# Conditional residual block: gated pooling, biased attention, expert feed-forward

A Trainium2 kernel in raw Bass, and a series of changes to it. Each change is traced through the code, then its result is given.

The kernel handles 8 blocks of 512 tokens: softmax-weighted pooling, 16-head attention with a bias, and a feed-forward part whose low-rank and output weights are chosen per row. Each engine has its own instruction queue, and block n's attention overlaps block n - 1's feed-forward, with the first and last steps unrolled around a `Fori` loop. TensorE writes eight single-bank PSUM tensors, which ScalarE and VectorE read back; GpSimd subtracts score maxima and prepares row weights in SBUF. Large products are split into high and low parts held as `F32R`. Counting semaphores, with thresholds computed from the block and group index, order every hand-over and every reuse of a buffer.

## The inputs

The reference program's inputs, by name, type and shape:

~~~text
x: float32 [128, 32, 128]
itok_B_0_2: int32 [128]
itok_Sx32_0_1023: int32 [32, 32]
condB_uprev: float32 [128]
itok_B_0_7: int32 [128]
itok_B_0_15: int32 [128]
mask_SxS_bk0: bool [32, 32]
mask_Sx32_bk1: bool [32, 32]
L0_cond_W1: float32 [128, 32]
L0_cond_b1: float32 [32]
L0_cond_v: float32 [32]
L1_cond_Wq: float32 [128, 128]
L1_cond_bq: float32 [128]
L1_cond_Wk: float32 [128, 128]
L1_cond_bk: float32 [128]
L1_cond_Wv: float32 [128, 128]
L1_cond_bv: float32 [128]
L1_cond_Wo: float32 [128, 128]
L1_cond_bo: float32 [128]
L2_cond_wi: float32 [512, 128]
L2_cond_wo: float32 [128, 512]
L2_cond_common_wi_a: float32 [16, 128]
L2_cond_common_wi_b: float32 [512, 16]
L2_cond_common_wo_a: float32 [16, 512]
L2_cond_common_wo_b: float32 [128, 16]
L2_cond_experts_wi_a: float32 [8, 16, 128]
L2_cond_experts_wi_b: float32 [8, 512, 16]
L2_cond_experts_wo_a: float32 [8, 16, 512]
L2_cond_experts_wo_b: float32 [8, 128, 16]
L3_cond_fc1_w: float32 [512, 128]
L3_cond_fc1_b: float32 [512]
L3_cond_fc2_w: float32 [96, 512]
L3_cond_fc2_b: float32 [96]
L3_cond_experts_w: float32 [16, 32, 512]
L3_cond_experts_b: float32 [16, 32]
~~~

## The kernel

This version passes the check below. Parts that the changes do not touch are left out, as marked.

~~~python
from contextlib import ExitStack
import concourse.bass as bass
from concourse import mybir
F32 = mybir.dt.float32
F32R = mybir.dt.float32r
I32 = mybir.dt.int32
U8 = mybir.dt.uint8
ALU = mybir.AluOpType
ACT = mybir.ActivationFunctionType
AX = mybir.AxisListType
P = 128
B = 128
S = 32
D = 128
Q4 = P // S
G = 4
TOK = G * P
NBLK = B * S // TOK
ROWS = G * Q4
TILES = B // Q4
A0 = 32
TH = 3
H = 16
DH = D // H
HG = 4
H4 = H // HG
F = 512
FC = F // P
RANK = 16
E2 = 8
E3 = 16
PART = 32
SHARED = D - PART
SCALE = DH ** -0.5
NEG = -1e30
LAM_MAX, LAM_RATE, ALPHA = 10.0, 5.0, 2.0
# ... lines 37 to 40 left out
R_IA, R_IB, R_OA, R_OB, R_FB, R_END = 0, D, D + F, D + 2 * F, 2 * D + 2 * F, 3 * D + 2 * F
# ... lines 42 to 44 left out
EARLY = W_END + R_END + I_END
DMA_ROWS = [r for r in range(ROWS) if r % Q4 != Q4 - 1]
def cond_resid_kernel(nc, xt, xn, ints, bools, cols, attn_w, rank_w, ffn_w, fc2t, e3t, out):
    with ExitStack() as ctx:
        def sb(name, shape, dt=F32):
            return ctx.enter_context(nc.sbuf_tensor(name, shape, dt))
        def bank(name):
            return ctx.enter_context(nc.psum_tensor(name, [P, 512], F32))
        def sem(name):
            return ctx.enter_context(nc.semaphore(name))
# ... lines 55 to 71 left out
        def parts(name, shape):
            return sb(name + "_h", shape, F32R), sb(name + "_l", shape, F32R)
# ... lines 74 to 118 left out
        x2T = sb("x2T", [D, TOK])
        x2p = parts("x2", [D, TOK])
        lowm = sb("lowm", [P, TOK])
        lowp = parts("lowp", [P, TOK])
        outn = lowm[:, :].rearrange("p (g d) -> p g d", g=G)
        x3T = sb("x3T", [D, TOK])
        x3p = parts("x3", [D, TOK])
        x3bn = sb("x3bn", [P, 2, TOK])
        x3b, x3n = (x3bn[:, k, :] for k in range(2))
        btmp = x3bn[:, :, :].rearrange("p k (t s) -> p (k t) s", s=S)
        hT = sb("hT", [P, FC, TOK])
        hid = sb("hid", [P, FC, TOK])
        rw = sb("rw", [P, ROWS, FC, D])
        o_s = sb("o_s", [P, G, D])
        pA0, pA1, pS0, pS1, pV, pB0, pB1, pB2 = (
            bank(n) for n in ("pA0", "pA1", "pS0", "pS1", "pV", "pB0", "pB1", "pB2"))
        pS = [pS0, pS1]
        GIN = [pB1, pB2, pS0, pS1]
        WOUT = [[pB1, pA0, pB0, pB2], [pB1, pS0, pB0, pB2]]
        ld_cols, ld_ints, ld_bools, ld_scorer, ld_w1 = (
            sem("ld_cols"), sem("ld_ints"), sem("ld_bools"), sem("ld_scorer"), sem("ld_w1"))
        ld_attn, ld_rank, ld_ffn, ld_rw = sem("ld_attn"), sem("ld_rank"), sem("ld_ffn"), sem("ld_rw")
        ld_xT, ld_xN, st_out = sem("ld_xT"), sem("ld_xN"), sem("st_out")
        prep = sem("prep")
        w_high, w_low = sem("w_high"), sem("w_low")
        prep_act, prep_pe, prep_pool = sem("prep_act"), sem("prep_pe"), sem("prep_pool")
        ids_sb = sem("ids_sb")
        tables, vblk_sb, busy_sb = sem("tables"), sem("vblk_sb"), sem("busy_sb")
        h_ps, th_sb, s_ps = sem("h_ps"), sem("th_sb"), sem("s_ps")
        l0_step, l0_exp, spread_sb, pool_ps, x1_sb = (
            sem("l0_step"), sem("l0_exp"), sem("spread_sb"), sem("pool_ps"), sem("x1_sb"))
        q_ps, k_ps, v_ps = sem("q_ps"), sem("k_ps"), sem("v_ps")
        bqk_sb, q_sb, k_sb, v_sb = sem("bqk_sb"), sem("q_sb"), sem("k_sb"), sem("v_sb")
# ... lines 152 to 165 left out
        def at(eng, s, value):
            if isinstance(value, int) and value <= 0:
                return
            eng.wait_ge(s, value)
        N_FFN, N_RW = 2, 1 + FC
        PREP_VEC = [0]
        def bias_steps(first, last):
            n = last - first
            def by_token(x):
                return x[:, :].unsqueeze(1).to_broadcast([P, n, S])
            def by_tile(x):
                return x[:, first:last].unsqueeze(2).to_broadcast([P, n, S])
# ... lines 178 to 182 left out
        def _(sp):
            def load_xT(i):
                at(sp, x1_sb, i)
                sp.dma_start(xT[:, :], xt[i]).then_inc(ld_xT, 16)
            def load_xN(i):
                at(sp, pool_ps, i)
                sp.dma_start(xN[:, :, :], xn[i]).then_inc(ld_xN, 16)
            def load_x(i):
                load_xT(i)
                load_xN(i)
            def store(i):
                at(sp, res_sb, i + 1)
                sp.dma_start(out[i], o_s[:, :, :]).then_inc(st_out, 16)
# ... lines 196 to 234 left out
        def _(pool):
            ids_made = [0]
            def step(ins):
                ids_made[0] += 1
                ins.then_inc(ids_sb, 1)
                pool.wait_ge(ids_sb, ids_made[0])
            def wrap(col, width, n):
                x, t = intf[:, col:col + width], under[:, 0:width]
                step(pool.tensor_scalar(t, x, 0.0, float(n), ALU.is_lt, ALU.mult))
                step(pool.tensor_tensor(x, x, t, ALU.add))
                step(pool.tensor_scalar(x, x, 0.0, float(n - 1), ALU.max, ALU.min))
# ... lines 246 to 269 left out
            def third_layer_ids():
                wrap(I_E3, B, E3)
                step(pool.tensor_scalar(oh3[:, :], intf[0:E3 + 1, I_E3:I_E3 + B], cols_s[0:E3 + 1, C_E3:C_E3 + 1],
                                        None, ALU.is_equal))
                assert ids_made[0] == IDS_OH3
            def second_layer_ids():
                wrap(I_E2, B, E2)
                step(pool.tensor_copy(e2i[:, :], intf[:, I_E2:I_E2 + B]))
            def later_ids():
                step(pool.tensor_scalar(oh2[:, :], intf[:, I_E2:I_E2 + B], cols_s[:, C_E2:C_E2 + 1], ALPHA,
                                        ALU.is_equal, ALU.mult))
                step(pool.tensor_copy(e3i[:, :], intf[:, I_E3:I_E3 + B]))
                assert ids_made[0] == IDS_END
            def values_home():
                pool.memset(vb[:, :, :, :, :], 0.0).then_inc(prep_pool, 1)
                pool.wait_ge(prep_pool, 1)
                for q in range(Q4):
                    pool.memset(vb[S * q:S * q + S, :, :, q, DH:DH + 1], 1.0).then_inc(prep_pool, 1)
                pool.wait_ge(prep_pool, 1 + Q4)
            values_home()
            scorer_blocks()
            indices()
            strength()
            third_layer_ids()
            second_layer_ids()
            def subtract_max(i, g):
                at(pool, mx_sb, G * i + g + 1)
                pool.tensor_tensor(sc[:, g % 2, :, :], sc[:, g % 2, :, :],
                                   rmax[:, g % 2, :].unsqueeze(2).to_broadcast([P, H, S]),
                                   ALU.subtract).then_inc(sub_sb, 1)
            def biased_x3(i):
                at(pool, x3_sb, 2 * i + 1)
                at(pool, x3t_ps, i)
                pool.tensor_tensor(x3b[:, :].rearrange("p (r s) -> p r s", s=S),
                                   x3T[:, :].rearrange("p (r s) -> p r s", s=S),
                                   fbias[:, bass.ds(ROWS * i, ROWS)].unsqueeze(2).to_broadcast([P, ROWS, S]),
                                   ALU.add).then_inc(x3b_sb, 1)
            def expert_weights(i, part):
                if isinstance(i, int) and i == NBLK - 1:
                    pool.wait_ge(row_ps, part + 1)
                elif part == 0:
                    at(pool, fin_ps, i + 1)
                for r in range(Q4 * part, Q4 * part + Q4):
                    e = pool.value_load(e3i[0:1, bass.ds(ROWS * i + r, 1)], min_val=0, max_val=E3 - 1)
                    pool.tensor_copy(rw[:, r, :, SHARED:D],
                                     e3t_s[:, bass.ds(e, 1), :, :].rearrange("p o c n -> p (o c) n"))\
                        .then_inc(rw_sb, 1)
# ... lines 317 to 323 left out
            def weight_lows(to, first, width, n):
                at(pool, w_high, n)
                pool.tensor_tensor(ffn_p[1][:, to:to + width], ffn_s[:, first:first + width],
                                   ffn_p[0][:, to:to + width], ALU.subtract).then_inc(w_low, 1)
            halves = cols_s[:, C_HEAD:C_HEAD + H4].rearrange("p (k o) -> p k o", k=2)
            pool.tensor_tensor(emask[:, :], halves[:, :, 0], halves[:, :, 1], ALU.add).then_inc(bpair_sb, 1)
            pool.wait_ge(bpair_sb, 1)
            pool.tensor_tensor(emask[:, :], emask[:, :], emask[:, :], ALU.add).then_inc(bpair_sb, 1)
            subtract_max(0, 0)
            subtract_max(0, 1)
# ... lines 334 to 338 left out
            weight_lows(N_EIA, W_EIA, P + F, 1)
            subtract_max(0, 2)
            weight_lows(N_FC1, W_FC1, F, 2)
            subtract_max(0, 3)
            weight_lows(N_I, W_I, F, 3)
            def step_of(n):
                at(pool, x3b_sb, n - 1)
                if isinstance(n, int) and n == 1:
                    pool.wait_ge(weff_sb, E2)
                    pool.wait_ge(w_low, 3)
                out_weights(n - 1)
                if isinstance(n, int) and n == 1:
                    pool.wait_ge(ld_rw, 16 * N_RW)
                subtract_max(n, 0)
                subtract_max(n, 1)
                expert_weights(n - 1, 0)
                subtract_max(n, 2)
                expert_weights(n - 1, 1)
                subtract_max(n, 3)
                expert_weights(n - 1, 2)
                expert_weights(n - 1, 3)
                biased_x3(n - 1)
            step_of(1)
            with pool.Fori(2, NBLK) as n:
                step_of(n)
            out_weights(NBLK - 1)
            for part in range(G):
                expert_weights(NBLK - 1, part)
            biased_x3(NBLK - 1)
        @block.scalar
        def _(act):
# ... lines 370 to 372 left out
            act.wait_ge(ld_cols, 16)
            act.activation(lam[:, :], cols_s[:, C_U:C_U + TILES], ACT.Exp, scale=-LAM_RATE).then_inc(prep_act, 1)
            def tanh(i):
                at(act, h_ps, i + 1)
                act.activation(th[:, :], pV[:, 0:P], ACT.Tanh, bias=scorer_s[:, 0:1]).then_inc(th_sb, 1)
            def l0_exps(i):
                at(act, l0_step, L0_STEPS * i + 3)
                act.activation(l0e[:, :, :], l0s[:, :, :], ACT.Exp).then_inc(l0_exp, 1)
            def spread_weights(i):
                at(act, l0_step, L0_STEPS * (i + 1))
                at(act, pool_ps, i)
                for q in range(Q4):
                    k = slice(S * q, S * q + S)
                    act.activation(poolP[k, :, k], poolT[k, :, :], ACT.Copy).then_inc(spread_sb, 1)
            def queries(i):
                at(act, q_ps, i + 1)
                at(act, sc_ps, HG * i)
                act.activation(qT[:, :], pA1[:, :], ACT.Identity, bias=bqk[:, 0:1]).then_inc(q_sb, 1)
            def values(i):
                at(act, v_ps, i + 1)
                for q in range(Q4):
                    part = slice(S * q, S * q + S)
                    act.activation(vb[part, :, :, q, 0:DH].rearrange("p g h d -> p (g h) d"),
                                   pV[part, :].rearrange("p (n d) -> p n d", d=DH), ACT.Copy).then_inc(v_sb, 1)
            def exps(i, g):
                t = G * i + g
                at(act, sub_sb, t + 1)
                at(act, pt_sb, t - 1)
                act.activation(ex[:, g % 2, :, :], sc[:, g % 2, :, :], ACT.Exp).then_inc(ex_sb, 1)
            def relu(i, c):
                at(act, hid_ps, FC * i + c + 1)
                act.activation(hid[:, c, :], [pB1, pB2, pB0, pB1][c][:, :], ACT.Relu).then_inc(hid_sb, 1)
            def gelu(i, c):
                at(act, g_ps, FC * i + c + 1)
                act.activation(hT[:, c, :], GIN[c][:, :], ACT.Gelu,
                               bias=cols_s[:, C_FC1B + c:C_FC1B + c + 1]).then_inc(g_sb, 1)
            def out_rows(i):
                at(act, out_ps, G * (i + 1))
                act.activation(outn[:, :, :].rearrange("p g d -> p (g d)"), pB2[:, :], ACT.Copy).then_inc(outn_sb, 1)
            def out_factor():
                act.wait_ge(aT_ps, 1)
                act.activation(aT[:, :], pA1[:, :], ACT.Copy).then_inc(aT_sb, 1)
            def expert_out(half, j):
                act.wait_ge(weff_ps, Q4 * half + j + 1)
                act.activation(weff[:, 2 * j:2 * j + 2, 2 * half:2 * half + 2, :].rearrange("p k c d -> p c k d"),
                               WOUT[half][j][:, :].rearrange("p (c k d) -> p c k d", c=2, k=2),
                               ACT.Copy).then_inc(weff_sb, 1)
            def x2_high(i):
                at(act, x2_sb, i + 1)
                act.activation(x2p[0][:, :], x2T[:, :], ACT.Copy).then_inc(x2h_sb, 1)
            def table(n, function):
                at(act, tables, 2 * n - (2 if function is ACT.Exp else 1))
                act.activation(spare[:, :], cols_s[:, C_IOTA:C_IOTA + 1], function).then_inc(tables, 1)
            def weight_highs(to, first, width):
                act.activation(ffn_p[0][:, to:to + width], ffn_s[:, first:first + width], ACT.Copy).then_inc(w_high, 1)
            def token_major(i, ps=pB0):
                at(act, x3t_ps, i + 1)
                act.activation(x3n[:, :], ps[:, :], ACT.Copy).then_inc(x3n_sb, 1)
            def next_x():
                act.wait_ge(x1_sb, 1)
                act.dma_start(xT[:, :], xt[1]).then_inc(ld_xT, 16)
                act.wait_ge(pool_ps, 1)
                act.dma_start(xN[:, :, :], xn[1]).then_inc(ld_xN, 16)
            for hg in range(HG):
                k = slice(S * hg, S * hg + S)
                act.activation(bqk[k, :], cols_s[k, C_BQ:C_BK + HG].rearrange("p (b a) -> p a b", b=2)[:, hg, :],
                               ACT.Copy).then_inc(bqk_sb, 1)
            act.wait_ge(ld_scorer, 32)
            tanh(0)
            l0_exps(0)
            act.wait_ge(busy_sb, 2)
            spread_weights(0)
            act.wait_ge(prep, P_COUNT)
            act.activation(ltab[:, :], ctab[:, :], ACT.Ln).then_inc(prep_act, 1)
            next_x()
            act.wait_ge(bqk_sb, HG)
            queries(0)
            act.activation(spare[:, :], cols_s[:, C_IOTA:C_IOTA + 1], ACT.Exp).then_inc(prep_act, 1)
            act.wait_ge(prep_act, 3)
            act.wait_ge(prep_pool, 1 + Q4)
            values(0)
            act.wait_ge(ld_ffn, 16 * N_FFN)
            weight_highs(N_EIA, W_EIA, P + F)
            exps(0, 0)
# ... lines 457 to 474 left out
            x2_high(0)
            def step_of(n, last, next_block=True):
                queries(n)
                table(n, ACT.Exp)
# ... lines 479 to 513 left out
        def _(pe):
            mm = pe.matmul
            def keep_busy(n, ps, w):
                for _ in range(n):
                    mm(ps[:, :], w[:, 0:P], w[:, 0:TOK], start=True, stop=True)
            def scorer_in(i):
                at(pe, ld_xT, 16 * (i + 1))
                at(pe, x2_sb, i - 1)
                rows = xT[:, :].rearrange("p (g q s) -> p g q s", g=G, q=Q4)
                for q in range(Q4):
                    last = mm(pV[S * q:S * q + S, 0:P], w1_s[:, 0:A0], rows[:, :, q, :], start=True, stop=True)
                last.then_inc(h_ps, 1)
            def scorer_out(i):
                at(pe, th_sb, i + 1)
                at(pe, q_sb, i)
                mm(pA1[:, 0:P], vblk[:, :], th[:, :], start=True, stop=True).then_inc(s_ps, 1)
            def pooling(i):
                at(pe, ld_xN, 16 * (i + 1))
                at(pe, spread_sb, Q4 * (i + 1))
                at(pe, k_sb, i)
                for g in range(G):
                    last = mm(pA0[:, P * g:P * g + P], xN[:, g, :], poolP[:, g, :], start=True, stop=True)
                last.then_inc(pool_ps, 1)
            def project(i, ps, w, done):
                at(pe, x1_sb, i + 1)
                mm(ps[:, :], w[:, :], x1T[:, :], start=True, stop=True).then_inc(done, 1)
            def queries(i):
                project(i, pA1, wq_s, q_ps)
            def keys(i):
                project(i, pA0, wk_s, k_ps)
            def values(i):
                at(pe, th_sb, (1 if i == 0 else min(i + 2, NBLK)) if isinstance(i, int) else i + 2)
                for g in range(G):
                    last = mm(pV[:, P * g:P * g + P], x1T[:, P * g:P * g + P], wv_s[:, :], start=True, stop=True)
                last.then_inc(v_ps, 1)
            def by_head(ps):
                return ps[:, :].rearrange("p (h g t) -> p h g t", h=H4, g=G)
# ... lines 551 to 567 left out
            def weigh(i, hg):
                at(pe, pt_sb, HG * i + hg + 1)
                if hg == 0:
                    at(pe, v_sb, Q4 * (i + 1))
                if hg == 2:
                    at(pe, on_sb, HG * i + 2)
                w = Q4 * (DH + 1)
                for g in range(G):
                    for h4 in range(H4):
                        at_col = (hg % 2) * G * w + g * w
                        last = mm(pV[S * h4:S * h4 + S, at_col:at_col + w], pt[:, hg % 2, G * h4 + g, :],
                                  vb[:, g, H4 * hg + h4, :, :], start=True, stop=True)
                last.then_inc(pv_ps, 1)
            def attn_out(i):
                at(pe, o_sb, i + 1)
                mm(pV[:, :], wo_s[:, :], oT[:, :, :], start=True, stop=True).then_inc(wo_ps, 1)
            def parts3(ps, w, x, start, stop, low=None):
                mm(ps, w[0], x[0], start=start, stop=False)
                mm(ps, w[1], x[0], start=False, stop=False)
                if low is not None:
                    at(pe, *low)
                return mm(ps, w[0], x[1], start=False, stop=stop)
            def weight(first, c=0):
                return [w[:, first + P * c:first + P * c + P] for w in ffn_p]
            def chunk(pair, c):
                return [w[:, c, :] for w in pair]
            def whole(pair):
                return [w[:, :] for w in pair]
            HID = [pB1, pB2, pB0, pB1]
            def low(i):
                at(pe, x2h_sb, i + 1)
                at(pe, x3_sb, 2 * i - 1)
                parts3(pB0[:, :], weight(N_EIA), whole(x2p), True, True, (x2l_sb, i + 1)).then_inc(low_ps, 1)
            def hidden(i, c):
                if c == 1:
                    at(pe, res_sb, i - 1 if isinstance(i, int) and i == NBLK - 1 else i)
                if c == 2:
                    at(pe, x3n_sb, i - 1 if isinstance(i, int) and i == NBLK - 1 else i)
                if c == 3:
                    at(pe, hid_sb, FC * i + 1)
                parts3(HID[c][:, :], weight(N_I, c), whole(x2p), True, False)
            def hidden_expert(i, c):
                at(pe, low_sb, 2 * (i + 1))
                parts3(HID[c][:, :], weight(N_EIB, c), whole(lowp), False, True, (lowl_sb, i + 1)).then_inc(hid_ps, 1)
            def out_rows(i):
                at(pe, hid_sb, FC * (i + 1))
                for g in range(G):
                    at(pe, rwo_sb[g], 16 * len(DMA_ROWS) // G * (i + 1))
                    at(pe, rwp_sb, G * i + g + 1)
                    for c in range(FC):
                        for q in range(Q4):
                            tok = slice(P * g + S * q, P * g + S * q + S)
                            last = mm(pB2[S * q:S * q + S, P * g:P * g + P], hid[:, c, tok],
                                      rwo[:, Q4 * g + q, c, :], start=(c == 0), stop=(c == FC - 1))
                    last.then_inc(out_ps, 1)
            def out_turn(i):
                at(pe, outn_sb, i + 1)
                for g in range(G):
                    last = pe.transpose(pB0[:, P * g:P * g + P], outn[:, g, :], ident[:, :])
                last.then_inc(outT_ps, 1)
            def out_factor():
                pe.wait_ge(ld_ffn, 16 * N_FFN)
                pe.wait_ge(q_sb, 1)
                for c in range(FC):
                    last = pe.transpose(pA1[:, P * c:P * c + P], ffn_s[:, W_EOA + P * c:W_EOA + P * c + P],
                                        ident[:, :])
                last.then_inc(aT_ps, 1)
            def base_out(half, j):
                if half == 0 and j == 0:
                    pe.wait_ge(prep, P_WO)
                if half == 0 and j == 1:
# ... lines 639 to 664 left out
            def fc1(i):
# ... lines 666 to 673 left out
                for c in range(FC - 1):
                    mm(GIN[c][:, :], weight(N_FC1, c)[0], x3p[1][:, :], start=False, stop=True).then_inc(g_ps, 1)
                parts3(GIN[FC - 1][:, :], weight(N_FC1, FC - 1), whole(x3p), True, True).then_inc(g_ps, 1)
            def token_major(i, ps=pB0):
                at(pe, x3b_sb, i + 1)
                if not (isinstance(i, int) and i >= NBLK - 2):
                    at(pe, low_sb, 2 * (i + 2) - 1)
                for g in range(G):
                    last = pe.transpose(ps[:, P * g:P * g + P], x3b[:, P * g:P * g + P], ident[:, :])
                last.then_inc(x3t_ps, 1)
            def final(i, g, ps=pB2):
                if g == 0:
                    at(pe, rw_sb, ROWS * (i + 1))
                    at(pe, g_sb, FC * (i + 1))
                for c in range(FC):
                    for q in range(Q4):
                        tok = slice(P * g + S * q, P * g + S * q + S)
                        last = mm(ps[S * q:S * q + S, P * g:P * g + P], hT[:, c, tok],
                                  rw[:, Q4 * g + q, c, :], start=(c == 0), stop=(c == FC - 1))
                if ps is not pB2:
                    last.then_inc(row_ps, 1)
                elif g == G - 1:
                    last.then_inc(fin_ps, 1)
            LAST = [pV, pA1, pA0, pB1]
# ... lines 698 to 710 left out
            def factor(first, width):
                return rank_s[0:RANK, first:first + width]
            def prepare_wi():
                mm(pB0[:, :], factor(R_IA, D), factor(R_IB, F), start=True, stop=True).then_inc(prep_pe, 1)
            def prepare_wo():
                for c in range(FC):
                    last = mm(pB1[:, P * c:P * c + P], factor(R_OA + P * c, P), factor(R_OB, D), start=True, stop=True)
                last.then_inc(prep_pe, 1)
                mm(pB2[:, 0:1], wo_s[:, :], cols_s[:, C_BV:C_BV + 1], start=True, stop=True).then_inc(prep_pe, 1)
            def prepare_last_bias():
                pe.wait_ge(ids_sb, IDS_OH3)
                mm(pB2[:, P:P + B], rank_s[:, R_FB:R_END], oh3[:, :], start=True, stop=True).then_inc(prep_pe, 1)
            pe.wait_ge(busy_sb, 1)
            keep_busy(9, pS0, x2p[0])
            pe.wait_ge(ld_w1, 16)
            pe.sem_inc(fin_ps, 1)
            scorer_in(0)
            keep_busy(2, pS0, x2p[0])
            pe.wait_ge(vblk_sb, 1 + Q4)
            scorer_out(0)
            keep_busy(14, pS0, x2p[0])
            pooling(0)
            keep_busy(2, pS0, x2p[0])
            pe.wait_ge(ld_attn, 16)
            keys(0)
            queries(0)
            values(0)
            pe.wait_ge(ld_rank, 16)
            pe.wait_ge(ld_cols, 16)
            prepare_wo()
            keep_busy(3, pS0, x2p[0])
            scores(0, 0)
            keep_busy(3, pA0, x2p[0])
            prepare_wi()
            prepare_last_bias()
            keep_busy(4, pA0, x2p[0])
            scores(0, 1)
            keep_busy(3, pA0, x2p[0])
            base_out(0, 0)
            out_factor()
# ... lines 751 to 774 left out
            def step_of(n, last, next_block=True):
# ... lines 776 to 792 left out
                if next_block:
                    scorer_out(n + 1)
                if last is not None:
                    final(last, 2)
                scores(n, 0)
                if last is not None:
                    final(last, 3)
                values(n)
                if last is not None:
                    hidden(n - 1, 0)
                    hidden_expert(n - 1, 0)
                scores(n, 1)
                hidden(n - 1, 1)
                hidden_expert(n - 1, 1)
                weigh(n, 0)
                hidden(n - 1, 2)
                hidden_expert(n - 1, 2)
                weigh(n, 1)
                hidden(n - 1, 3)
                hidden_expert(n - 1, 3)
                weigh(n, 2)
                out_rows(n - 1)
                weigh(n, 3)
                if next_block:
                    pooling(n + 1)
                out_turn(n - 1)
                attn_out(n)
                fc1(n - 1)
            step_of(1, None)
            with pe.Fori(2, NBLK - 1) as n:
                step_of(n, n - 2)
            step_of(NBLK - 1, NBLK - 3, False)
            low(NBLK - 1)
            final(NBLK - 2, 0, pA0)
            final(NBLK - 2, 1, pA0)
            for c in range(FC):
                hidden(NBLK - 1, c)
                hidden_expert(NBLK - 1, c)
            final(NBLK - 2, 2, pA0)
            out_rows(NBLK - 1)
            final(NBLK - 2, 3, pA0)
            out_turn(NBLK - 1)
            token_major(NBLK - 2, pA1)
            keep_busy(2, pS0, ffn_p[0])
            fc1(NBLK - 1)
            token_major(NBLK - 1, pB0)
            final_by_chunk(NBLK - 1)
        @block.vector
        def _(dve):
            tt, ts, stt = dve.tensor_tensor, dve.tensor_scalar, dve.scalar_tensor_tensor
            def step(ins):
                PREP_VEC[0] += 1
                ins.then_inc(prep, 1)
                dve.wait_ge(prep, PREP_VEC[0])
            def prepare_pooling():
                dve.wait_ge(ld_ints, 16)
                step(dve.tensor_copy(intf[:, :], ints_s[:, :]))
                assert PREP_VEC[0] == P_INTS
                step(ts(cnt[:, :], intf[:, I_TYPE:I_TYPE + TILES], 0.0, None, ALU.is_equal))
                step(stt(neg_c[:, :], intf[:, I_TYPE:I_TYPE + TILES], 1.0, cnt[:, :], ALU.is_equal, ALU.subtract))
                dve.wait_ge(ld_cols, 16)
                mask_tokens(0, TILES)
                count_tokens(0, G)
            def mask_tokens(first, last):
                n = last - first
                step(tt(masked[:, first:last, :], cols_s[:, C_SIGN:C_SIGN + S].unsqueeze(1).to_broadcast([P, n, S]),
                        neg_c[:, first:last].unsqueeze(2).to_broadcast([P, n, S]), ALU.is_equal))
            def count_tokens(first, last):
                c = cnt[:, first:last]
                step(dve.tensor_reduce(c, masked[:, first:last, :], AX.X, ALU.add))
                step(ts(c, c, -1.0, float(S), ALU.mult, ALU.add))
            def prepare_hits():
                dve.wait_ge(ids_sb, IDS_IDX)
                step(tt(hits[:, :, :], idxm[:, :].unsqueeze(1).to_broadcast([P, S, S]),
                        cols_s[:, C_IOTA:C_IOTA + S].unsqueeze(2).to_broadcast([P, S, S]), ALU.is_equal))
            def prepare_counts():
                step(dve.tensor_reduce(ntab[:, :], hits[:, :, :], AX.X, ALU.add))
                step(ts(ctab[:, :], ntab[:, :], 1.0, None, ALU.max))
                assert PREP_VEC[0] == P_COUNT
                step(ts(ztab[:, :], ntab[:, :], -0.5, -2 * NEG, ALU.add, ALU.mult))
                step(ts(ntab[:, :], mk[:, 0:S], -1.0, None, ALU.add))
            def prepare_bias():
                dve.wait_ge(prep_act, 2)
                dve.wait_ge(ids_sb, IDS_LAM)
                step(tt(ltab[:, :], ltab[:, :], ztab[:, :], ALU.min))
                for args in bias_steps(0, G):
                    step(tt(*args))
            def later_bias(first, last):
                for args in bias_steps(first, last):
                    step(tt(*args))
            def prepare_product(first, ps, n):
                dve.wait_ge(prep_pe, n)
                dve.wait_ge(ld_ffn, 16 * N_FFN)
                w = ffn_s[:, first:first + F]
                step(stt(w, ps[:, :], ALPHA, w, ALU.mult, ALU.add))
            def prepare_biases():
                dve.wait_ge(prep_pe, 4)
                step(tt(bo_eff[:, :], pB2[:, 0:1], cols_s[:, C_BO:C_BO + 1], ALU.add))
                step(dve.tensor_copy(fbias[:, :], pB2[:, P:P + B]))
                assert PREP_VEC[0] == P_FBIAS
            def pool_weights(i, part):
                n = L0_STEPS * i
                if part == 0:
                    at(dve, s_ps, i + 1)
                    stt(l0s[:, :, :], masked[:, bass.ds(G * i, G), :], NEG,
                        pA1[:, 0:P].rearrange("p (g l) -> p g l", g=G), ALU.mult, ALU.add).then_inc(l0_step, 1)
                    at(dve, l0_step, n + 1)
                    dve.tensor_reduce(l0m[:, :], l0s[:, :, :], AX.X, ALU.max).then_inc(l0_step, 1)
                    at(dve, l0_step, n + 2)
                    tt(l0s[:, :, :], l0s[:, :, :], l0m[:, :].unsqueeze(2).to_broadcast([P, G, S]),
                       ALU.subtract).then_inc(l0_step, 1)
                    return
                at(dve, l0_exp, i + 1)
                dve.tensor_reduce(l0d[:, :], l0e[:, :, :], AX.X, ALU.add).then_inc(l0_step, 1)
                at(dve, l0_step, n + 4)
                tt(l0r[:, :], l0d[:, :], cnt[:, bass.ds(G * i, G)], ALU.mult).then_inc(l0_step, 1)
                at(dve, l0_step, n + 5)
                dve.reciprocal(l0c[:, :], l0r[:, :]).then_inc(l0_step, 1)
                at(dve, l0_step, n + 6)
                tt(l0e[:, :, :], l0e[:, :, :], l0c[:, :].unsqueeze(2).to_broadcast([P, G, S]),
                   ALU.mult).then_inc(l0_step, 1)
                at(dve, l0_step, n + 7)
                at(dve, spread_sb, Q4 * i)
                dve.transpose(poolT[:, :, :], l0e[:, :, :]).then_inc(l0_step, 1)
            def x1(i):
                at(dve, pool_ps, i + 1)
                at(dve, x2_sb, i)
                tt(x1T[:, :], pA0[:, :], xT[:, :], ALU.add).then_inc(x1_sb, 1)
            def keys(i):
                at(dve, k_ps, i + 1)
                stt(kb[:, :, :], pA0[:, :].unsqueeze(1).to_broadcast([P, H4, TOK]), bqk[:, 1:2],
                    cols_s[:, C_HEAD:C_HEAD + H4].unsqueeze(2).to_broadcast([P, H4, TOK]),
                    ALU.add, ALU.mult).then_inc(k_sb, 1)
            def score_max(i, g):
                t = G * i + g
                at(dve, sc_ps, t + 1)
                at(dve, ex_sb, t - 1)
                stt(sc[:, g % 2, :, :].rearrange("p (h g) t -> p h (g t)", h=H4),
                    pS[g % 2][:, :].rearrange("p (h t) -> p h t", h=H4), SCALE,
                    bias[:, bass.ds(G * i, G), :].rearrange("p (o g) t -> p o (g t)", o=1).to_broadcast([P, H4, P]),
                    ALU.mult, ALU.add).then_inc(sc_sb, 1)
                at(dve, sc_sb, t + 1)
                dve.tensor_reduce(rmax[:, g % 2, :], sc[:, g % 2, :, :], AX.X, ALU.max).then_inc(mx_sb, 1)
            def turn(i, g):
                t = G * i + g
                at(dve, ex_sb, t + 1)
                at(dve, pv_ps, t - 1)
                dve.transpose(pt[:, g % 2, :, :], ex[:, g % 2, :, :]).then_inc(pt_sb, 1)
            def normalise(i, pair):
                n = G // 2 * i + pair
                at(dve, pv_ps, 2 * n + 2)
                sums = pV[:, 0:2 * H * (DH + 1)].rearrange("p (n d) -> p n d", d=DH + 1)
                dve.reciprocal(rc[:, :, :, :].rearrange("p u g q -> p (u g q)"), sums[:, :, DH]).then_inc(rc_sb, 1)
                at(dve, rc_sb, n + 1)
                for u in range(2):
                    tt(on[:, :, :, 2 * pair + u, :],
                       sums[:, H * u:H * u + H, 0:DH].rearrange("p (g q) d -> p g q d", q=Q4),
                       rc[:, u, :, :].unsqueeze(3).to_broadcast([P, G, Q4, DH]), ALU.mult).then_inc(on_sb, 1)
                if pair == 0:
                    return
                at(dve, on_sb, 2 * n + 2)
                dve.transpose(oT[:, :, :], on[:, :, :, :, :].rearrange("p g q a d -> p g (q a d)")).then_inc(o_sb, 1)
            def x2(i):
                at(dve, wo_ps, i + 1)
                stt(x2T[:, :], pV[:, :], bo_eff[:, 0:1], x1T[:, :], ALU.add, ALU.add).then_inc(x2_sb, 1)
            def x2_low(i):
                at(dve, x2h_sb, i + 1)
                tt(x2p[1][:, :], x2T[:, :], x2p[0][:, :], ALU.subtract).then_inc(x2l_sb, 1)
            def rows_of(x, i):
                return x[:, bass.ds(ROWS * i, ROWS)].unsqueeze(2).to_broadcast([P, ROWS, S])
            def by_row(x):
                return x[:, :].rearrange("p (r s) -> p r s", s=S)
            def mask_low(i):
                at(dve, low_ps, i + 1)
                tt(by_row(lowm), by_row(pB0), rows_of(oh2, i), ALU.mult).then_inc(low_sb, 1)
                at(dve, low_sb, 2 * i + 1)
                dve.tensor_copy(lowp[0][:, :], lowm[:, :]).then_inc(low_sb, 1)
                at(dve, low_sb, 2 * i + 2)
                tt(lowp[1][:, :], lowm[:, :], lowp[0][:, :], ALU.subtract).then_inc(lowl_sb, 1)
            def x3(i):
                at(dve, outT_ps, i + 1)
                tt(x3T[:, :], pB0[:, :], x2T[:, :], ALU.add).then_inc(x3_sb, 1)
                at(dve, x3_sb, 2 * i + 1)
                dve.tensor_copy(x3p[0][:, :], x3T[:, :]).then_inc(x3_sb, 1)
                at(dve, x3_sb, 2 * i + 2)
                tt(x3p[1][:, :], x3T[:, :], x3p[0][:, :], ALU.subtract).then_inc(x3l_sb, 1)
            def result(i):
                at(dve, fin_ps, i + 2)
                at(dve, x3n_sb, i + 1)
                at(dve, st_out, 16 * (i + 1))
                tt(o_s[:, :, :].rearrange("p g d -> p (g d)"), pB2[:, :], x3n[:, :], ALU.add).then_inc(res_sb, 1)
            dve.memset(x2p[0][:, :].bitcast(F32), 1.0).then_inc(busy_sb, 1)
            dve.memset(poolP[:, :, :], 0.0).then_inc(busy_sb, 1)
            dve.wait_ge(busy_sb, 2)
            def result_from(i, ps):
                at(dve, x3n_sb, i + 1)
                at(dve, st_out, 16 * (i + 1))
                tt(o_s[:, :, :].rearrange("p g d -> p (g d)"), ps[:, :], x3n[:, :], ALU.add).then_inc(res_sb, 1)
            def result_of_group(g):
                at(dve, end_ps, g + 1)
                if g == 0:
                    at(dve, x3n_sb, NBLK)
                    at(dve, st_out, 16 * NBLK)
                tt(o_s[:, g, :], [pV, pA1, pA0, pB1][g][:, 0:P], x3n[:, P * g:P * g + P], ALU.add).then_inc(end_sb, 1)
            prepare_pooling()
            pool_weights(0, 0)
            pool_weights(0, 1)
            x1(0)
            prepare_hits()
            prepare_counts()
            dve.wait_ge(bqk_sb, HG)
            keys(0)
            prepare_bias()
            score_max(0, 0)
            score_max(0, 1)
            prepare_product(W_O, pB1, 1)
            assert PREP_VEC[0] == P_WO
            turn(0, 0)
            score_max(0, 2)
            prepare_product(W_I, pB0, 3)
            assert PREP_VEC[0] == P_PRODUCTS
            prepare_biases()
            turn(0, 1)
            score_max(0, 3)
            count_tokens(G, TILES)
            pool_weights(1, 0)
            turn(0, 2)
            normalise(0, 0)
            pool_weights(1, 1)
            turn(0, 3)
            normalise(0, 1)
            later_bias(G, 2 * G)
            x2(0)
            x1(1)
            x2_low(0)
            def step_of(n, last, next_block=True):
                if last is not None:
                    x2_low(n - 1)
                if last is None:
                    dve.wait_ge(ids_sb, IDS_END)
                mask_low(n - 1)
                keys(n)
                if next_block:
                    pool_weights(n + 1, 0)
                score_max(n, 0)
                score_max(n, 1)
                if last is not None:
                    result(last)
                turn(n, 0)
                score_max(n, 2)
                turn(n, 1)
                score_max(n, 3)
                turn(n, 2)
                normalise(n, 0)
                if next_block:
                    pool_weights(n + 1, 1)
                if last is None:
                    later_bias(2 * G, TILES)
                turn(n, 3)
                normalise(n, 1)
                x3(n - 1)
                x2(n)
                if next_block:
                    x1(n + 1)
            step_of(1, None)
            with dve.Fori(2, NBLK - 1) as n:
                step_of(n, n - 2)
# ... lines 1060 to 1063 left out
            dve.wait_ge(row_ps, G)
            result_from(NBLK - 2, pA0)
            for g in range(G):
                result_of_group(g)
IDS_IDX = 7
IDS_LAM = 11
IDS_OH3 = 15
IDS_END = 21
P_INTS = 1
P_COUNT = 9
P_WO = 16
P_PRODUCTS = 17
P_FBIAS = 19
L0_STEPS = 8
def kernel(**inputs):
# ... lines 1079 to 1082 left out
    def ca(x):
        return np.ascontiguousarray(x)
    def quads(x):
        return np.tile(x, (Q4, 1))
    def by_tile(x):
        return np.repeat(x.reshape(TILES, Q4).T, S, axis=0)
# ... lines 1089 to 1110 left out
    cols[0:TH * A0, C_B1] = np.tile(a["L0_cond_b1"], TH)
    cols[0:TH * A0, C_V:C_V + P] = np.tile(a["L0_cond_v"][:, None], (TH, P))
    cols[:, C_IDENT:C_END] = np.eye(P)
    attn_w = np.concatenate([np.tile(a["L0_cond_W1"], (1, TH)), a["L1_cond_Wq"].T, a["L1_cond_Wk"].T,
# ... lines 1115 to 1139 left out
    for name in arrays:
        arrays[name] = ca(arrays[name])
        args[name] = nc.dram_tensor(name + "_dram", arrays[name].shape, mybir.dt.from_np(arrays[name].dtype),
                                    kind="ExternalInput").ap()
    out = nc.dram_tensor("out_dram", (NBLK, P, G, D), F32, kind="ExternalOutput").ap()
# ... lines 1145 to 1149 left out
~~~

## The check

Each version is built for the chip and then run in the instruction-level simulator with its race detector on. The run must end, and the outputs must be finite and agree with the reference within bounds. A version can fail by a data race (a PSUM bank conflict among them), a semaphore race, a deadlock, NaN or inf, wrong values, a read of memory that it has not written, or a refusal by the build. The simulator fills memory that was never written with NaN and refuses most reads of bytes that still belong to an earlier tile.

## Change 1, to the kernel above

~~~diff
--- before.py
+++ after.py
@@ -130,8 +130,9 @@
         hid = sb("hid", [P, FC, TOK])
         rw = sb("rw", [P, ROWS, FC, D])
         o_s = sb("o_s", [P, G, D])
-        pA0, pA1, pS0, pS1, pV, pB0, pB1, pB2 = (
-            bank(n) for n in ("pA0", "pA1", "pS0", "pS1", "pV", "pB0", "pB1", "pB2"))
+        pooled = ctx.enter_context(nc.psum_tensor("pooled", [P, Q4, 512], F32))
+        pA0, pA1, pS0, pS1 = (pooled[:, q, :] for q in range(Q4))
+        pV, pB0, pB1, pB2 = (bank(n) for n in ("pV", "pB0", "pB1", "pB2"))
         pS = [pS0, pS1]
         GIN = [pB1, pB2, pS0, pS1]
         WOUT = [[pB1, pA0, pB0, pB2], [pB1, pS0, pB0, pB2]]
@@ -298,7 +299,7 @@
                                    rmax[:, g % 2, :].unsqueeze(2).to_broadcast([P, H, S]),
                                    ALU.subtract).then_inc(sub_sb, 1)
             def biased_x3(i):
-                at(pool, x3_sb, 2 * i + 1)
+                at(pool, x3l_sb, i + 1)
                 at(pool, x3t_ps, i)
                 pool.tensor_tensor(x3b[:, :].rearrange("p (r s) -> p r s", s=S),
                                    x3T[:, :].rearrange("p (r s) -> p r s", s=S),
@@ -353,8 +354,8 @@
                 subtract_max(n, 1)
                 expert_weights(n - 1, 0)
                 subtract_max(n, 2)
+                subtract_max(n, 3)
                 expert_weights(n - 1, 1)
-                subtract_max(n, 3)
                 expert_weights(n - 1, 2)
                 expert_weights(n - 1, 3)
                 biased_x3(n - 1)
@@ -441,7 +442,6 @@
             tanh(0)
             l0_exps(0)
             act.wait_ge(busy_sb, 2)
-            spread_weights(0)
             act.wait_ge(prep, P_COUNT)
             act.activation(ltab[:, :], ctab[:, :], ACT.Ln).then_inc(prep_act, 1)
             next_x()
@@ -527,9 +527,17 @@
                 at(pe, th_sb, i + 1)
                 at(pe, q_sb, i)
                 mm(pA1[:, 0:P], vblk[:, :], th[:, :], start=True, stop=True).then_inc(s_ps, 1)
+            def first_pooling():
+                pe.wait_ge(ld_xN, 16)
+                pe.wait_ge(l0_step, L0_STEPS)
+                for g in range(G):
+                    for q in range(Q4):
+                        k = slice(S * q, S * q + S)
+                        last = mm(pooled[:, q, S * g:S * g + S], xN[k, g, :], poolT[k, g, :], start=True, stop=True)
+                last.then_inc(pool_ps, 1)
             def pooling(i):
                 at(pe, ld_xN, 16 * (i + 1))
-                at(pe, spread_sb, Q4 * (i + 1))
+                at(pe, spread_sb, Q4 * i)
                 at(pe, k_sb, i)
                 for g in range(G):
                     last = mm(pA0[:, P * g:P * g + P], xN[:, g, :], poolP[:, g, :], start=True, stop=True)
@@ -609,12 +617,13 @@
             def hidden_expert(i, c):
                 at(pe, low_sb, 2 * (i + 1))
                 parts3(HID[c][:, :], weight(N_EIB, c), whole(lowp), False, True, (lowl_sb, i + 1)).then_inc(hid_ps, 1)
-            def out_rows(i):
-                at(pe, hid_sb, FC * (i + 1))
-                for g in range(G):
+            def out_rows(i, *groups):
+                for g in groups:
                     at(pe, rwo_sb[g], 16 * len(DMA_ROWS) // G * (i + 1))
                     at(pe, rwp_sb, G * i + g + 1)
                     for c in range(FC):
+                        if g == 0 and c in (0, FC - 1):
+                            at(pe, hid_sb, FC * i + max(c, FC - 2) + 1)
                         for q in range(Q4):
                             tok = slice(P * g + S * q, P * g + S * q + S)
                             last = mm(pB2[S * q:S * q + S, P * g:P * g + P], hid[:, c, tok],
@@ -728,9 +737,9 @@
             keep_busy(2, pS0, x2p[0])
             pe.wait_ge(vblk_sb, 1 + Q4)
             scorer_out(0)
-            keep_busy(14, pS0, x2p[0])
-            pooling(0)
-            keep_busy(2, pS0, x2p[0])
+            keep_busy(12, pS0, x2p[0])
+            first_pooling()
+            keep_busy(2, pV, x2p[0])
             pe.wait_ge(ld_attn, 16)
             keys(0)
             queries(0)
@@ -810,9 +819,11 @@
                 weigh(n, 1)
                 hidden(n - 1, 3)
                 hidden_expert(n - 1, 3)
+                out_rows(n - 1, 0)
                 weigh(n, 2)
-                out_rows(n - 1)
+                out_rows(n - 1, 1, 2)
                 weigh(n, 3)
+                out_rows(n - 1, 3)
                 if next_block:
                     pooling(n + 1)
                 out_turn(n - 1)
@@ -829,7 +840,7 @@
                 hidden(NBLK - 1, c)
                 hidden_expert(NBLK - 1, c)
             final(NBLK - 2, 2, pA0)
-            out_rows(NBLK - 1)
+            out_rows(NBLK - 1, *range(G))
             final(NBLK - 2, 3, pA0)
             out_turn(NBLK - 1)
             token_major(NBLK - 2, pA1)
@@ -912,12 +923,17 @@
                 tt(l0e[:, :, :], l0e[:, :, :], l0c[:, :].unsqueeze(2).to_broadcast([P, G, S]),
                    ALU.mult).then_inc(l0_step, 1)
                 at(dve, l0_step, n + 7)
-                at(dve, spread_sb, Q4 * i)
+                at(dve, spread_sb, Q4 * (i - 1))
                 dve.transpose(poolT[:, :, :], l0e[:, :, :]).then_inc(l0_step, 1)
             def x1(i):
                 at(dve, pool_ps, i + 1)
                 at(dve, x2_sb, i)
                 tt(x1T[:, :], pA0[:, :], xT[:, :], ALU.add).then_inc(x1_sb, 1)
+            def first_x1():
+                dve.wait_ge(pool_ps, 1)
+                by_slot = lambda x: x[:, :].rearrange("p (g q s) -> p q g s", g=G, q=Q4)
+                tt(by_slot(x1T), pooled[:, :, 0:P].rearrange("p q (g s) -> p q g s", g=G), by_slot(xT),
+                   ALU.add).then_inc(x1_sb, 1)
             def keys(i):
                 at(dve, k_ps, i + 1)
                 stt(kb[:, :, :], pA0[:, :].unsqueeze(1).to_broadcast([P, H4, TOK]), bqk[:, 1:2],
@@ -997,8 +1013,8 @@
             prepare_pooling()
             pool_weights(0, 0)
             pool_weights(0, 1)
-            x1(0)
             prepare_hits()
+            first_x1()
             prepare_counts()
             dve.wait_ge(bqk_sb, HG)
             keys(0)
@@ -1014,7 +1030,7 @@
             prepare_biases()
             turn(0, 1)
             score_max(0, 3)
-            count_tokens(G, TILES)
+            count_tokens(G, 2 * G)
             pool_weights(1, 0)
             turn(0, 2)
             normalise(0, 0)
@@ -1044,6 +1060,8 @@
                 score_max(n, 3)
                 turn(n, 2)
                 normalise(n, 0)
+                if last is None:
+                    count_tokens(2 * G, TILES)
                 if next_block:
                     pool_weights(n + 1, 1)
                 if last is None:
~~~

The change runs block 0's pooling as per-quadrant matmuls into one four-bank `pooled` tensor without `spread_weights(0)`, splits `out_rows` by group, divides `count_tokens`, and reorders Pool work. Two things are to be checked: whether the new `spread_sb` thresholds order every access to `poolT` and `poolP`, and whether the `hid_sb` waits in `out_rows` cover each `hid` chunk and the reuse of `pB2`.

Each call of `spread_weights(i)` adds 4 to `spread_sb`; without block 0's call the total after block i is 4·i. `pooling(i)` waits for `Q4 * i`, all four copies of its own block. The transpose into `poolT` waits for `Q4 * (i - 1)`, the previous block's reads. For block 1 that is no wait, but the earlier reader is `first_pooling`, and `first_x1` has already passed `dve.wait_ge(pool_ps, 1)`. That count sits on the last of 16 matmuls, which complete in program order (the Trainium skill, "TensorE: Matmul & The Clock Gate"). `spread_weights` overwrites `poolP` only after `at(act, pool_ps, i)`. Every access is ordered. The `pooled` banks are safe too: `first_pooling` waits for `l0_step` at 8, past the read of `pA1`, each row quadrant has its own bank, and PE next writes these banks after `keys(0)` has waited for `x1_sb`.

Group 0 of `out_rows` waits for `hid_sb` at 4·i + 3 before chunk 0 and 4·i + 4 before chunk 3. Each `relu(i, c)` adds one after its own `hid_ps` count, so three counts cover chunks 0 to 2, including `relu(i, 1)`, the reader of `pB2`. Groups 1 to 3 stand behind both waits on the PE queue. `out_turn` waits for `outn_sb` before PE writes `pB2` again.

Verdict: it passes the check.

Result: the version passed the check.

## Change 2, to the kernel above

~~~diff
--- before.py
+++ after.py
@@ -298,7 +298,7 @@
                                    rmax[:, g % 2, :].unsqueeze(2).to_broadcast([P, H, S]),
                                    ALU.subtract).then_inc(sub_sb, 1)
             def biased_x3(i):
-                at(pool, x3_sb, 2 * i + 1)
+                at(pool, x3l_sb, i + 1)
                 at(pool, x3t_ps, i)
                 pool.tensor_tensor(x3b[:, :].rearrange("p (r s) -> p r s", s=S),
                                    x3T[:, :].rearrange("p (r s) -> p r s", s=S),
@@ -353,8 +353,8 @@
                 subtract_max(n, 1)
                 expert_weights(n - 1, 0)
                 subtract_max(n, 2)
+                subtract_max(n, 3)
                 expert_weights(n - 1, 1)
-                subtract_max(n, 3)
                 expert_weights(n - 1, 2)
                 expert_weights(n - 1, 3)
                 biased_x3(n - 1)
@@ -1014,7 +1014,7 @@
             prepare_biases()
             turn(0, 1)
             score_max(0, 3)
-            count_tokens(G, TILES)
+            count_tokens(G, 2 * G)
             pool_weights(1, 0)
             turn(0, 2)
             normalise(0, 0)
@@ -1044,6 +1044,8 @@
                 score_max(n, 3)
                 turn(n, 2)
                 normalise(n, 0)
+                if last is None:
+                    count_tokens(2 * G, TILES)
                 if next_block:
                     pool_weights(n + 1, 1)
                 if last is None:
~~~

The change makes `biased_x3` wait on `x3l_sb`, moves `subtract_max(n, 3)` ahead of `expert_weights(n - 1, 1)`, and counts the tokens of columns from `2 * G` in the first `step_of`. Two things are to be checked: whether each `cnt` column is final before `pool_weights` reads it, and whether the Pool queue's waits on `mx_sb` and `x3l_sb` can always be met in the new order.

`pool_weights(i, 1)` reads the four columns of `cnt` from `G * i`. `prepare_pooling` counts columns 0 to 3, `count_tokens(G, 2 * G)` counts 4 to 7 before `pool_weights(1, 0)`, and `step_of(1, None)` counts 8 to 31 just before `pool_weights(2, 1)`, which reads 8 to 11. `masked` was filled for all 32 columns, and each `step` ends with `dve.wait_ge(prep, PREP_VEC[0])`, so the counts have landed before they are read.

`subtract_max(n, 3)` waits for `mx_sb` at 4n + 4, raised by `score_max(n, 3)`. Its `at(dve, ex_sb, t - 1)` needs `exps(n, 1)`, hence `subtract_max(n, 1)`, which is ahead on the Pool queue. The `rw_sb` counts of `expert_weights(n - 1, 1)` serve `final` of block n - 1, which PE runs one step later.

`biased_x3(n - 1)` waits for `x3l_sb` at n, one count per `x3`. That instruction follows both `x3_sb` counts, so `x3T` is written. `x3(n - 1)` stands behind `normalise(n, 1)`, which needs `subtract_max(n, 3)`, already issued, and `x3` waits for no `x3b_sb`. Every wait is met.

Verdict: it passes the check.

Result: the version passed the check.

## Change 3, to the kernel above

~~~diff
--- before.py
+++ after.py
@@ -298,7 +298,7 @@
                                    rmax[:, g % 2, :].unsqueeze(2).to_broadcast([P, H, S]),
                                    ALU.subtract).then_inc(sub_sb, 1)
             def biased_x3(i):
-                at(pool, x3_sb, 2 * i + 1)
+                at(pool, x3l_sb, i + 1)
                 at(pool, x3t_ps, i)
                 pool.tensor_tensor(x3b[:, :].rearrange("p (r s) -> p r s", s=S),
                                    x3T[:, :].rearrange("p (r s) -> p r s", s=S),
@@ -353,8 +353,8 @@
                 subtract_max(n, 1)
                 expert_weights(n - 1, 0)
                 subtract_max(n, 2)
+                subtract_max(n, 3)
                 expert_weights(n - 1, 1)
-                subtract_max(n, 3)
                 expert_weights(n - 1, 2)
                 expert_weights(n - 1, 3)
                 biased_x3(n - 1)
@@ -609,9 +609,8 @@
             def hidden_expert(i, c):
                 at(pe, low_sb, 2 * (i + 1))
                 parts3(HID[c][:, :], weight(N_EIB, c), whole(lowp), False, True, (lowl_sb, i + 1)).then_inc(hid_ps, 1)
-            def out_rows(i):
-                at(pe, hid_sb, FC * (i + 1))
-                for g in range(G):
+            def out_rows(i, *groups):
+                for g in groups:
                     at(pe, rwo_sb[g], 16 * len(DMA_ROWS) // G * (i + 1))
                     at(pe, rwp_sb, G * i + g + 1)
                     for c in range(FC):
@@ -810,9 +809,11 @@
                 weigh(n, 1)
                 hidden(n - 1, 3)
                 hidden_expert(n - 1, 3)
+                out_rows(n - 1, 0)
                 weigh(n, 2)
-                out_rows(n - 1)
+                out_rows(n - 1, 1, 2)
                 weigh(n, 3)
+                out_rows(n - 1, 3)
                 if next_block:
                     pooling(n + 1)
                 out_turn(n - 1)
@@ -829,7 +830,7 @@
                 hidden(NBLK - 1, c)
                 hidden_expert(NBLK - 1, c)
             final(NBLK - 2, 2, pA0)
-            out_rows(NBLK - 1)
+            out_rows(NBLK - 1, *range(G))
             final(NBLK - 2, 3, pA0)
             out_turn(NBLK - 1)
             token_major(NBLK - 2, pA1)
~~~

The change splits `out_rows` into groups placed around `weigh(n, 2)` and `weigh(n, 3)`, takes out its `hid_sb` wait, and alters the order and one wait of the Pool engine's work. Two things are to be checked: whether the Pool queue's waits on `mx_sb` and `x3l_sb` can always be met, and whether every `hid` chunk is written by `relu` before `out_rows` reads it.

`subtract_max(n, 3)` waits for `mx_sb` at 4n + 4 from `score_max(n, 3)`, whose `ex_sb` wait reaches back to `subtract_max(n, 1)`, earlier on the Pool queue. `biased_x3(n - 1)` waits for `x3l_sb` at n, one count per `x3`, and `x3(n - 1)` waits for nothing from `biased_x3(n - 1)`. The Pool waits can be met.

`out_rows(0, 0)` in step 1 waits only on `rwo_sb[g]` and `rwp_sb`. The last wait on `relu` work ahead of it is in `hidden(0, 3)`: `at(pe, hid_sb, FC * i + 1)`, one count, `relu(0, 0)`. That covers `hid` chunk 0, the first matmul's operand.

That matmul also writes `pB2`, which `hidden_expert(0, 1)` filled and `relu(0, 1)` reads. No printed wait ahead of it asks for the second `hid_sb` count, so PE may overwrite the bank while ScalarE reads it. The Trainium skill ("PSUM — Partial Sum Buffer") calls two engines in one bank and quadrant at once a collision. Chunks 1 to 3 of `hid` are likewise read unguarded, but those matmuls come after chunk 0's, so `pB2` breaks first.

Verdict: it fails with a data race.

Result: the version failed with a data race.

~~~text
PsumBankConflict: PSUM bank conflict (core 0): PE WRITE(pB2) and the earlier Activation READ(pB2) both use PSUM bank 7, partitions 0-31, and nothing orders them: the earlier instruction is Activation instruction #58 and engine PE is only synchronized with Activation instructions through #57. Two engines may not access one 2048-byte PSUM bank within the same 32-partition quadrant at the same time, reads included and whether or not their bytes overlap (here partitions 0-127 on Activation and 0-31 on PE): the bank is one single-ported RAM per partition and the hardware does not arbitrate. On trn2 the NEFF runs to completion and NRT reports TRAINIUM_NC_ERROR_TYPE_PSUM_COLLISION (NRT_EXEC_COMPLETED_WITH_ERR, code 1004), a colliding read can return corrupted data and a colliding Activation or DVE write is mostly dropped; measured for every pairing of a PE write, an Activation read or write and a DVE read or write in one block, clean across quadrants and across banks. Order the two with a semaphore wait, or put them on different banks. (neuron-cc's scheduler fences such pairs, in a pass concourse does not run; Tile serializes the accesses to each PSUM bank.)
[cut]
~~~

## Change 4, to the kernel above

~~~diff
--- before.py
+++ after.py
@@ -298,7 +298,7 @@
                                    rmax[:, g % 2, :].unsqueeze(2).to_broadcast([P, H, S]),
                                    ALU.subtract).then_inc(sub_sb, 1)
             def biased_x3(i):
-                at(pool, x3_sb, 2 * i + 1)
+                at(pool, x3l_sb, i + 1)
                 at(pool, x3t_ps, i)
                 pool.tensor_tensor(x3b[:, :].rearrange("p (r s) -> p r s", s=S),
                                    x3T[:, :].rearrange("p (r s) -> p r s", s=S),
@@ -353,8 +353,8 @@
                 subtract_max(n, 1)
                 expert_weights(n - 1, 0)
                 subtract_max(n, 2)
+                subtract_max(n, 3)
                 expert_weights(n - 1, 1)
-                subtract_max(n, 3)
                 expert_weights(n - 1, 2)
                 expert_weights(n - 1, 3)
                 biased_x3(n - 1)
@@ -615,6 +615,8 @@
                     at(pe, rwo_sb[g], 16 * len(DMA_ROWS) // G * (i + 1))
                     at(pe, rwp_sb, G * i + g + 1)
                     for c in range(FC):
+                        if g == 0 and c in (0, FC - 1):
+                            at(pe, hid_sb, FC * i + max(c, FC - 2) + 1)
                         for q in range(Q4):
                             tok = slice(P * g + S * q, P * g + S * q + S)
                             last = mm(pB2[S * q:S * q + S, P * g:P * g + P], hid[:, c, tok],
~~~

The change adds `hid_sb` waits before the first and last chunks of group 0 in `out_rows`, keeps its opening wait, makes `biased_x3` wait on `x3l_sb`, and moves `subtract_max(n, 3)` earlier. Two things are to be checked: whether all `hid_sb` values waited for are reached without `out_rows` itself, and whether the Pool queue's waits on `mx_sb` and `x3l_sb` can always be met.

`out_rows(i)` opens with `at(pe, hid_sb, FC * (i + 1))`, that is 4·i + 4. The inserted waits, in group 0 only, ask for 4·i + 3 at chunk 0 and 4·i + 4 at chunk 3, so neither exceeds what the opening wait has seen. The four counts come from `relu(i, 0)` to `relu(i, 3)`, which wait for `hid_ps` at 4·i + 1 to 4·i + 4. Those are raised by `hidden_expert(i, c)`, and all four calls stand ahead of `out_rows` on the PE queue. None of these counts depends on `out_rows(i)`.

`subtract_max(n, 3)` waits for `mx_sb` at 4n + 4, raised by `score_max(n, 3)`. That needs `ex_sb` at 4n + 2, which follows from `subtract_max(n, 1)`, ahead on the Pool queue. The postponed `expert_weights(n - 1, 1)` raises only `rw_sb`, which PE's `final` for block n - 1 needs a step later. `biased_x3(n - 1)` waits for `x3l_sb` at n, raised by the third instruction of `x3(n - 1)`, after `x3T` is written. `x3` waits for `outT_ps` and `x3_sb`, never for `x3b_sb`, so both waits are met.

Verdict: it passes the check.

Result: the version passed the check.
